# A change to a kernel

A Trainium2 kernel in raw Bass. Each change is traced through the code before it is run; then its result is given, and at the end why.

## The inputs

From the reference program:

~~~python
kernel_name = 'mk_rec_standalone_d1_rec_r8_ef249e'
_drawn_inputs = setup_inputs
def setup_inputs(seed: int=0):
    np.random.seed(seed)
    _w = jnp.asarray
    def _rec_inputs():
        import jax
        import jax.numpy as jnp
        _rk = jax.random.key(seed)
        r_q = -9.80646e-05 + 1.00041 * jax.random.normal(jax.random.fold_in(_rk, 1), (2048, 128), jnp.float32)
        r_k = -9.97791e-05 + 0.999858 * jax.random.normal(jax.random.fold_in(_rk, 2), (2048, 200, 128), jnp.float32)
        r_mask = jax.random.randint(jax.random.fold_in(_rk, 3), (2048, 200), 0, 2, jnp.int32)
        return (r_q, r_k, r_mask)
    r_q, r_k, r_mask = _rec_inputs()
    def _L0_rec_setup():
        import jax, jax.numpy as jnp
        import numpy as np
        B, L, D, H = (512, 200, 128, 64)
        NEG = -1000000000.0
        key = jax.random.key(seed)
        ks = jax.random.split(key, 6)
        q = jax.random.normal(ks[0], (B, D), dtype=jnp.float32)
        k = jax.random.normal(ks[1], (B, L, D), dtype=jnp.float32)
        mask = jax.random.randint(ks[2], (B, L), 0, 2, dtype=jnp.int32)
        W1 = jax.random.normal(ks[3], (4 * D, H), dtype=jnp.float32) * (1.0 / np.sqrt(4 * D))
        b1 = jnp.zeros((H,), dtype=jnp.float32)
        alpha = jnp.full((1,), 0.25, dtype=jnp.float32)
        W2 = jax.random.normal(ks[4], (H, 1), dtype=jnp.float32) * (1.0 / np.sqrt(H))
        b2 = jnp.zeros((1,), dtype=jnp.float32)
        return {'q': q, 'k': k, 'mask': mask, 'W1': W1, 'b1': b1, 'alpha': alpha, 'W2': W2, 'b2': b2}
    _L0_rec_all = _L0_rec_setup()
    _L0_rec_in = {k: v for k, v in _L0_rec_all.items() if k in ('W1', 'b1', 'alpha', 'W2', 'b2')}
    del _L0_rec_all
    return {'r_q': r_q, 'r_k': r_k, 'r_mask': r_mask, 'L0_rec_W1': _L0_rec_in['W1'], 'L0_rec_b1': _L0_rec_in['b1'], 'L0_rec_alpha': _L0_rec_in['alpha'], 'L0_rec_W2': _L0_rec_in['W2'], 'L0_rec_b2': _L0_rec_in['b2']}
def setup_inputs(seed=0):
    import zlib
    import numpy as np
    out = dict(_drawn_inputs(seed))
    spreads = {'L0_rec_b1': (0.0, 0.275)}
    factors = {}
    for name, (base, spread) in spreads.items():
        noise = np.random.default_rng([zlib.crc32(name.encode()), seed]).standard_normal(out[name].shape)
        drawn = base * np.exp(spread * noise) if base else spread * noise
        out[name] = jnp.asarray(drawn.astype(out[name].dtype))
    for name, factor in factors.items():
        out[name] = (out[name] * factor).astype(out[name].dtype)
    return out
~~~

## The kernel

This version passes the check below.

~~~python
from contextlib import ExitStack
import concourse.bass as bass
from concourse import mybir
F32 = mybir.dt.float32
I32 = mybir.dt.int32
ALU = mybir.AluOpType
ACT = mybir.ActivationFunctionType
AX_X = mybir.AxisListType.X
P = 128
B, L, D, H = 2048, 200, 128, 64
SUB = 16
KP = P // SUB
J = L // KP
TILES = B // SUB
GT = 4
GROUPS = TILES // GT
SLOTS = 10
LAG = 6
AHEAD = SLOTS - LAG - 1
STEPS = TILES + LAG + 2
QUADS = 4
QP = P // QUADS
HALF_Q = QP // 2
BQ = SUB // QUADS
CD = D // QP
HALVES = 2
PAIRS = 4
TBUF = 3
CUTS = [0, 6, 12, 18, J]
HEAD_J = 12
HSETS = 3
NEG = -1000000000.0
def ge(eng, sem, value):
    if value > 0:
        eng.wait_ge(sem, value)
def attention_pooling(nc, r_q, r_k, r_mask, W1, b1, alpha, W2, b2, out):
    k_tiles = r_k.rearrange("(n b) (i j) d -> n (b i) (j d)", b=SUB, i=KP)
    mask_rows = r_mask.rearrange("(g s c w) l -> g c s w l", s=GT, c=QUADS, w=BQ)
    out_rows = out.rearrange("(g s c w) d -> g c s w d", s=GT, c=QUADS, w=BQ)
    q_rows = r_q.rearrange("(t y a w) d -> a y t (w d)", y=QP, a=QUADS, w=BQ)
    w1_rows = W1.rearrange("(f x) h -> x f h", x=QP)
    probs_dram = nc.dram_tensor("probs_scratch", [2, P, L], F32, kind="Internal").ap()
    probs_tiles = probs_dram.rearrange("x (c h s w) (i j) -> x h s c (w i) j", c=QUADS, h=2, s=GT, i=KP)[:, 0]
    with ExitStack() as ctx:
        def sb(name, shape, dt=F32):
            return ctx.enter_context(nc.sbuf_tensor(name, shape, dt))
        def ps(name, shape):
            return ctx.enter_context(nc.psum_tensor(name, shape, F32))
        def sem(name):
            return ctx.enter_context(nc.semaphore(name))
        keys = sb("keys", [P, SLOTS, J * D])
        keysT = sb("keysT", [P, TBUF, J * P])
        weff = sb("weff", [P, 2, BQ, CD, H])
        act = sb("act", [P, HALVES, QUADS, L])
        masks = sb("masks", [P, 2, L], I32)
        logits = sb("logits", [P, L])
        expd = sb("expd", [P, 2, L])
        probs_k = sb("probs_k", [P, 2, GT, J])
        pool_w = sb("pool_w", [P, 2, J, SUB])
        parts = sb("parts", [P, GT, D])
        pooled = sb("pooled", [P, 2, D])
        neg_max = sb("neg_max", [P, 1])
        exp_sum = sb("exp_sum", [P, 2])
        inv_sum = sb("inv_sum", [P, 2])
        own_b = sb("own_b", [P, SUB])
        quad_b = sb("quad_b", [P, SUB])
        place = sb("place", [P, GT, P])
        neg = sb("neg", [P, L])
        nshift = sb("nshift", [P, GROUPS])
        qX = sb("qX", [P, TILES, BQ, CD])
        wq = sb("wq", [P, CD, H])
        wk = sb("wk", [P, CD, H])
        al = sb("al", [P, 1])
        al1 = sb("al1", [P, 1])
        sgn2 = sb("sgn2", [P, 1])
        sgn = sb("sgn", [P, 1])
        wp = sb("wp", [P, CD, H])
        b1s = sb("b1s", [P, 1])
        b1c = sb("b1c", [P, 1])
        b2c = sb("b2c", [P, 1])
        w2c = sb("w2c", [P, 1])
        w2win = sb("w2win", [P, 2 * HALF_Q - 2])
        biast = sb("biast", [P, TILES, HALVES, QUADS])
        hP = ps("hP", [P, 6, 512])
        scoreP = ps("scoreP", [P, 512])
        poolP = ps("poolP", [P, 512])
        keys_in = [sem(f"keys_in{x}") for x in range(SLOTS)]
        mask_in = [sem(f"mask_in{x}") for x in range(2)]
        q_in = sem("q_in")
        w1_in = sem("w1_in")
        params_in = sem("params_in")
        consts_base = sem("consts_base")
        consts_done = sem("consts_done")
        zeroed = sem("zeroed")
        fold = sem("fold")
        qx_done = sem("qx_done")
        bias_mm = sem("bias_mm")
        bias_done = sem("bias_done")
        shift_mm = sem("shift_mm")
        keysT_done = sem("keysT_done")
        weffq_done = sem("weffq_done")
        weff_done = sem("weff_done")
        main_done = sem("main_done")
        t_done = sem("t_done")
        act_done = sem("act_done")
        score_done = sem("score_done")
        logits_ready = sem("logits_ready")
        scores_read = sem("scores_read")
        max_done = sem("max_done")
        exp_done = sem("exp_done")
        inv_done = sem("inv_done")
        probs_out = sem("probs_out")
        probs_in = [sem(f"probs_in{x}") for x in range(2 * GT)]
        poolw_done = sem("poolw_done")
        part_done = sem("part_done")
        parts_done = sem("parts_done")
        pooled_done = sem("pooled_done")
        pooled_moved = sem("pooled_moved")
        out_done = [sem(f"out_done{x}") for x in range(2)]
        w1 = act[:].rearrange("p k a l -> p (k a l)")[:, 0:4 * CD * H].rearrange("p (f c h) -> p f c h", f=4, c=CD)
        bias = keysT[:, 2, 0:TILES * HALVES * QUADS].rearrange("p (n k a) -> p n k a", k=HALVES, a=QUADS)
        q_sb = keys[:, SLOTS - 1, 0:B // P * D]
        block = ctx.enter_context(nc.Block())
        @block.sync
        def _(sp):
            def load_keys(n):
                sp.dma_start(keys[:, n % SLOTS, :], k_tiles[n]).then_inc(keys_in[n % SLOTS], 16)
            def load_mask(g):
                for c in range(QUADS):
                    sp.dma_start(masks[QP * c:QP * c + HALF_Q, g % 2, :],
                                 mask_rows[g, c]).then_inc(mask_in[g % 2], 16)
            sp.dma_start(al[:], alpha.rearrange("(a b) -> a b", b=1).broadcast_to([P, 1])).then_inc(params_in, 16)
            sp.dma_start(b2c[:], b2.rearrange("(a b) -> a b", b=1).broadcast_to([P, 1])).then_inc(params_in, 16)
            for r in range(2):
                sp.dma_start(b1c[H * r:H * r + H, :], b1.rearrange("(a b) -> a b", b=1)).then_inc(params_in, 16)
                sp.dma_start(w2c[H * r:H * r + H, :], W2).then_inc(params_in, 16)
            for a in range(QUADS):
                sp.dma_start(q_sb[QP * a:QP * a + QP, :].rearrange("y (t e) -> y t e", e=BQ * D),
                             q_rows[a]).then_inc(q_in, 16)
            for a in range(QUADS):
                sp.dma_start(w1[QP * a:QP * a + QP].rearrange("x f c h -> x (f c) h"),
                             w1_rows).then_inc(w1_in, 16)
            load_keys(0)
            for n in range(1, SLOTS):
                if n == 3:
                    sp.wait_ge(zeroed, 1)
                    load_mask(0)
                    load_mask(1)
                if n == SLOTS - 1:
                    sp.wait_ge(qx_done, 1)
                load_keys(n)
            for n in range(STEPS):
                if SLOTS <= n + AHEAD < TILES:
                    sp.wait_ge(part_done, n + AHEAD - SLOTS + 1)
                    load_keys(n + AHEAD)
                g = n // GT - 1
                if n % GT == 1 and 0 <= g < GROUPS - 2:
                    sp.wait_ge(scores_read, g + 1)
                    load_mask(g + 2)
                if n % GT == 0 and 0 <= g < GROUPS:
                    sp.wait_ge(exp_done, g + 1)
                    ge(sp, poolw_done, (g - 1) * GT)
                    sp.dma_start(probs_dram[g % 2], expd[:, g % 2, :]).then_inc(probs_out, 16)
                    sp.wait_ge(probs_out, (g + 1) * 16)
                    for t in range(GT):
                        sp.dma_start(probs_k[:, g % 2, t, :], probs_tiles[g % 2, t]
                                     ).then_inc(probs_in[GT * (g % 2) + t], 16)
                m = n - 1 - LAG
                if m % GT == GT - 1 and 0 <= m < TILES:
                    g = m // GT
                    sp.wait_ge(pooled_moved, g + 1)
                    for c in range(QUADS):
                        sp.dma_start(out_rows[g, c], pooled[QP * c:QP * c + HALF_Q, g % 2, :]
                                     ).then_inc(out_done[g % 2], 16)
            for x in range(2):
                sp.wait_ge(out_done[x], 16 * QUADS * (GROUPS // 2))
        @block.gpsimd
        def _(pool):
            g_ = nc.gpsimd
            def weights(n):
                ge(pool, weff_done, n)
                ge(pool, main_done, PAIRS * (n - 1))
                g_.tensor_tensor(weff[:, n % 2, :, :, :], qX[:, n, :, :].unsqueeze(3).broadcast_to([P, BQ, CD, H]),
                                 wp[:].unsqueeze(1).broadcast_to([P, BQ, CD, H]), ALU.mult
                                 ).then_inc(weffq_done, 1)
                pool.wait_ge(weffq_done, n + 1)
                g_.tensor_tensor(weff[:, n % 2, :, :, :], weff[:, n % 2, :, :, :],
                                 wk[:].unsqueeze(1).broadcast_to([P, BQ, CD, H]), ALU.add
                                 ).then_inc(weff_done, 1)
            g_.memset(own_b[:], 1.0).then_inc(consts_base, 1)
            g_.memset(quad_b[:], 0.0).then_inc(consts_base, 1)
            g_.memset(place[:], 0.0).then_inc(consts_base, 1)
            pool.wait_ge(fold, 7)
            pool.wait_ge(qx_done, 1)
            weights(0)
            pool.wait_ge(consts_base, 3)
            g_.affine_select(out=own_b[:], in_=own_b[:], compare_op=ALU.is_ge, fill=0.0, base=0,
                             pattern=[[-KP, SUB]], channel_multiplier=1).then_inc(consts_base, 1)
            pool.wait_ge(consts_base, 4)
            g_.affine_select(out=own_b[:], in_=own_b[:], compare_op=ALU.is_ge, fill=0.0, base=KP - 1,
                             pattern=[[KP, SUB]], channel_multiplier=-1).then_inc(consts_base, 1)
            for c in range(QUADS):
                pool.wait_ge(consts_base, 5 + c)
                g_.affine_select(out=quad_b[:], in_=quad_b[:], compare_op=ALU.not_equal, fill=1.0,
                                 base=-QP * c, pattern=[[-1, SUB]], channel_multiplier=1
                                 ).then_inc(consts_base, 1)
            pool.wait_ge(consts_base, 5 + QUADS)
            for t in range(GT):
                g_.tensor_copy(place[:, t, :].rearrange("p (c z) -> p c z", c=QUADS)[:, :, BQ * t:BQ * t + BQ],
                               quad_b[:].rearrange("p (c w) -> p c w", c=QUADS)).then_inc(consts_done, 1)
            for n in range(STEPS):
                if n + 1 < TILES:
                    weights(n + 1)
                m = n + 1 - LAG
                if 0 <= m < TILES:
                    g, t = m // GT, m % GT
                    pool.wait_ge(probs_in[GT * (g % 2) + t], (g // 2 + 1) * 16)
                    ge(pool, part_done, m - 1)
                    g_.tensor_tensor(pool_w[:, m % 2, :, :],
                                     probs_k[:, g % 2, t, :].unsqueeze(2).broadcast_to([P, J, SUB]),
                                     own_b[:].unsqueeze(1).broadcast_to([P, J, SUB]), ALU.mult
                                     ).then_inc(poolw_done, 1)
        @block.scalar
        def _(act_e):
            a_ = nc.scalar
            def scale_pair(p):
                if not 0 <= p < PAIRS * TILES:
                    return
                n, k, pair = p // PAIRS, p // 2 % 2, p % 2
                act_e.wait_ge(main_done, p + 1)
                if pair == 0:
                    ge(act_e, score_done, HALVES * (n - 1) + k + 1)
                for a in (2 * pair, 2 * pair + 1):
                    a_.activation(act[:, k, a, :], hP[:, 2 * (p % HSETS) + a % 2, 0:L], ACT.Identity,
                                  bias=biast[:, n, k, a:a + 1], scale=al[:]).then_inc(t_done, 1)
            def fill(g):
                a_.activation(logits[:], neg[:], ACT.Identity, bias=nshift[:, g:g + 1]).then_inc(logits_ready, 1)
            a_.preload_act_table(ACT.Exp)
            act_e.wait_ge(bias_done, QUADS + 1)
            for n in range(STEPS):
                m = n - 1 - LAG
                if 0 <= m < TILES:
                    act_e.wait_ge(part_done, m + 1)
                    ge(act_e, pooled_done, m // GT)
                    a_.activation(parts[:, m % GT, :], poolP[:, 0:D], ACT.Copy).then_inc(parts_done, 1)
                scale_pair(PAIRS * n - 1)
                scale_pair(PAIRS * n)
                if n == 0:
                    act_e.wait_ge(fold, 11)
                    fill(0)
                g = n // GT - 1
                if n % GT == 0 and 0 <= g < GROUPS:
                    act_e.wait_ge(max_done, g + 1)
                    ge(act_e, probs_out, (g - 1) * 16)
                    ge(act_e, inv_done, g - 1)
                    a_.activation(expd[:, g % 2, :], logits[:], ACT.Exp, bias=neg_max[:],
                                  accum_out=exp_sum[:, g % 2:g % 2 + 1]).then_inc(exp_done, 1)
                    if g + 1 < GROUPS:
                        act_e.wait_ge(exp_done, g + 1)
                        fill(g + 1)
                if m % GT == GT - 1 and 0 <= m < TILES:
                    g = m // GT
                    act_e.wait_ge(pooled_done, g + 1)
                    act_e.wait_ge(inv_done, g + 1)
                    ge(act_e, out_done[g % 2], g // 2 * 16 * QUADS)
                    a_.activation(pooled[:, g % 2, :], poolP[:, D:2 * D], ACT.Copy,
                                  scale=inv_sum[:, g % 2:g % 2 + 1]).then_inc(pooled_moved, 1)
                scale_pair(PAIRS * n + 1)
                scale_pair(PAIRS * n + 2)
        @block.vector
        def _(dve):
            v_ = nc.vector
            def transpose_piece(n, piece):
                if n >= TILES:
                    return
                if piece == 0:
                    dve.wait_ge(keys_in[n % SLOTS], (n // SLOTS + 1) * 16)
                    ge(dve, main_done, PAIRS * (n + 1 - TBUF))
                j0, j1 = CUTS[piece:piece + 2]
                v_.transpose(keysT[:, n % TBUF, j0 * D:j1 * D], keys[:, n % SLOTS, j0 * D:j1 * D]).then_inc(keysT_done, 1)
            def activate(p):
                if not 0 <= p < PAIRS * TILES:
                    return
                k, pair = p // 2 % 2, p % 2
                dve.wait_ge(t_done, 2 * p + 2)
                bank = 2 * (p % HSETS)
                v_.tensor_tensor(act[:, k, 2 * pair:2 * pair + 2, :], hP[:, bank:bank + 2, 0:L],
                                 act[:, k, 2 * pair:2 * pair + 2, :], ALU.max).then_inc(act_done, 1)
            def mask_scores(g):
                dve.wait_ge(score_done, HALVES * GT * (g + 1))
                dve.wait_ge(logits_ready, g + 1)
                dve.wait_ge(mask_in[g % 2], (g // 2 + 1) * (16 * QUADS))
                v_.copy_predicated(logits[:].rearrange("p (i j) -> p i j", i=KP),
                                   masks[:, g % 2, :].rearrange("p (i j) -> p i j", i=KP),
                                   scoreP[:, 0:L].rearrange("p (j i) -> p i j", i=KP)
                                   ).then_inc(scores_read, 1)
                dve.wait_ge(scores_read, g + 1)
                ge(dve, exp_done, g)
                v_.tensor_reduce(neg_max[:], logits[:], AX_X, ALU.max, negate=True).then_inc(max_done, 1)
            v_.memset(masks[:].rearrange("p a l -> p (a l)"), 0).then_inc(zeroed, 1)
            v_.memset(scoreP[:], 0.0)
            v_.memset(poolP[:], 0.0)
            v_.memset(w2win[:], 0.0).then_inc(zeroed, 1)
            v_.memset(neg[:], NEG).then_inc(zeroed, 1)
            dve.wait_ge(q_in, 16 * QUADS)
            v_.transpose(qX[:].rearrange("p (t y) w c -> p t (w c) y", y=QP), q_sb).then_inc(qx_done, 1)
            dve.wait_ge(w1_in, 16 * QUADS)
            dve.wait_ge(params_in, 6 * 16)
            v_.tensor_scalar(sgn2[:], al[:], 1.0, 2.0, ALU.is_le, ALU.mult).then_inc(fold, 1)
            v_.tensor_tensor(wq[:], w1[:, 0, :, :], w1[:, 2, :, :], ALU.add).then_inc(fold, 1)
            v_.tensor_tensor(wk[:], w1[:, 1, :, :], w1[:, 2, :, :], ALU.subtract).then_inc(fold, 1)
            dve.wait_ge(fold, 1)
            v_.tensor_scalar(sgn[:], sgn2[:], 1.0, None, ALU.subtract).then_inc(fold, 1)
            dve.wait_ge(fold, 4)
            v_.tensor_scalar(wk[:], wk[:], sgn[:], None, ALU.mult).then_inc(fold, 1)
            v_.tensor_scalar(wp[:], w1[:, 3, :, :], sgn[:], None, ALU.mult).then_inc(fold, 1)
            v_.tensor_scalar(wq[:], wq[:], sgn[:], None, ALU.mult).then_inc(fold, 1)
            v_.tensor_scalar(b1s[:], b1c[:], sgn[:], None, ALU.mult).then_inc(fold, 1)
            v_.tensor_scalar(al1[:], al[:], 1.0, None, ALU.subtract).then_inc(fold, 1)
            dve.wait_ge(zeroed, 2)
            for r in range(2):
                mm = v_.tensor_scalar(w2win[H * r:H * r + H, HALF_Q - 2 + r:HALF_Q - 1 + r], w2c[H * r:H * r + H, :],
                                      sgn[H * r:H * r + H, :], None, ALU.mult)
            mm.then_inc(fold, 1)
            for piece in range(2):
                transpose_piece(0, piece)
            dve.wait_ge(bias_mm, 1)
            dve.wait_ge(fold, 9)
            for a in range(QUADS):
                v_.tensor_scalar(bias[:, :, :, a], hP[:, a, 0:TILES * HALVES].rearrange("p (n k) -> p n k", k=HALVES),
                                 b1s[:], None, ALU.add).then_inc(bias_done, 1)
            dve.wait_ge(bias_done, QUADS)
            v_.tensor_scalar(biast[:], bias[:], al1[:], None, ALU.mult).then_inc(bias_done, 1)
            for piece in range(2, 4):
                transpose_piece(0, piece)
            dve.wait_ge(shift_mm, 1)
            v_.tensor_scalar(nshift[:], scoreP[:, 0:GROUPS], b2c[:], -1.0, ALU.add, ALU.mult).then_inc(fold, 1)
            for piece in range(2):
                transpose_piece(1, piece)
            for n in range(STEPS):
                g = n // GT - 1
                group = n % GT == 0 and 0 <= g < GROUPS
                transpose_piece(n + 1, 2)
                activate(PAIRS * n - 1)
                transpose_piece(n + 1, 3)
                activate(PAIRS * n)
                if group:
                    mask_scores(g)
                transpose_piece(n + 2, 0)
                activate(PAIRS * n + 1)
                if group:
                    dve.wait_ge(exp_done, g + 1)
                    ge(dve, pooled_moved, g - 1)
                    v_.reciprocal(inv_sum[:, g % 2:g % 2 + 1], exp_sum[:, g % 2:g % 2 + 1]).then_inc(inv_done, 1)
                transpose_piece(n + 2, 1)
                activate(PAIRS * n + 2)
        @block.tensor
        def _(pe):
            t_ = nc.tensor
            def pair_block(p, c):
                n, k, pair = p // PAIRS, p // 2 % 2, p % 2
                kT = keysT[:, n % TBUF, :].rearrange("p (j c y) -> p j c y", j=J, c=CD)
                for a in (2 * pair, 2 * pair + 1):
                    for r in range(2):
                        w = 2 * k + r
                        mm = t_.matmul(hP[H * r:H * r + H, 2 * (p % HSETS) + a % 2, 0:L],
                                       weff[QP * a:QP * a + QP, n % 2, w, c, :],
                                       kT[QP * a:QP * a + QP, :, c, KP * w:KP * w + KP],
                                       start=(c == 0), stop=(c == CD - 1))
                return mm
            def first_layer(p):
                begins = p < PAIRS * TILES
                if begins:
                    if p % PAIRS == 0:
                        pe.wait_ge(keysT_done, (len(CUTS) - 1) * (p // PAIRS + 1))
                        pe.wait_ge(weff_done, p // PAIRS + 1)
                    ge(pe, act_done, p - HSETS + 1)
                for c in range(CD // 2):
                    if p > 0:
                        mm = pair_block(p - 1, c + CD // 2)
                        if c == CD // 2 - 1:
                            mm.then_inc(main_done, 1)
                    if begins:
                        pair_block(p, c)
            def second_layer(n, k):
                pe.wait_ge(act_done, PAIRS * n + 2 * k + 2)
                if n == 0 and k == 0:
                    pe.wait_ge(fold, 11)
                if n % GT == 0 and k == 0:
                    ge(pe, scores_read, n // GT)
                t = HALVES * (n % GT) + k
                for a in range(QUADS):
                    mm = t_.matmul(scoreP[QP * a:QP * a + HALF_Q, 0:L],
                                   w2win[:, HALF_Q - 2 - 2 * t:2 * HALF_Q - 2 - 2 * t],
                                   act[:, k, a, :], start=(t == 0), stop=(t == HALVES * GT - 1))
                mm.then_inc(score_done, 1)
            def pool_keys(m, j0, j1):
                if j0 == 0:
                    pe.wait_ge(poolw_done, m + 1)
                    ge(pe, parts_done, m)
                    ge(pe, pooled_moved, m // GT)
                for j in range(j0, j1):
                    c = j % QUADS
                    mm = t_.matmul(poolP[QP * c:QP * c + SUB, 0:D], pool_w[:, m % 2, j, :],
                                   keys[:, m % SLOTS, j * D:(j + 1) * D], start=(j < QUADS), stop=(j + QUADS >= J))
                if j1 == J:
                    mm.then_inc(part_done, 1)
            def add_parts(g):
                pe.wait_ge(consts_done, GT)
                pe.wait_ge(parts_done, GT * (g + 1))
                for t in range(GT):
                    mm = t_.matmul(poolP[:, D:2 * D], place[:, t, :], parts[:, t, :], start=(t == 0),
                                   stop=(t == GT - 1))
                mm.then_inc(pooled_done, 1)
            pe.wait_ge(fold, 7)
            pe.wait_ge(qx_done, 1)
            q_cols = qX[:].rearrange("p n (k r) c -> p r c n k", r=2)
            for c in range(CD):
                for a in range(QUADS):
                    for r in range(2):
                        mm = t_.matmul(hP[H * r:H * r + H, a, 0:TILES * HALVES], wq[QP * a:QP * a + QP, c, :],
                                       q_cols[QP * a:QP * a + QP, r, c], start=(c == 0), stop=(c == CD - 1))
            mm.then_inc(bias_mm, 1)
            pe.wait_ge(fold, 10)
            pe.wait_ge(bias_done, QUADS)
            by_group = bias[:].rearrange("p (g s) k a -> p s k a g", s=GT)
            for s in range(GT):
                for k in range(HALVES):
                    t = HALVES * s + k
                    for a in range(QUADS):
                        mm = t_.matmul(scoreP[QP * a:QP * a + HALF_Q, 0:GROUPS],
                                       w2win[:, HALF_Q - 2 - 2 * t:2 * HALF_Q - 2 - 2 * t], by_group[:, s, k, a, :],
                                       start=(t == 0), stop=(t == HALVES * GT - 1))
            mm.then_inc(shift_mm, 1)
            for n in range(STEPS):
                m = n - LAG
                late = n > LAG and m % GT == 0
                if n < TILES:
                    first_layer(PAIRS * n)
                    first_layer(PAIRS * n + 1)
                if n == TILES:
                    first_layer(PAIRS * n)
                if late and m <= TILES:
                    add_parts(m // GT - 1)
                if 0 <= m < TILES and not late:
                    pool_keys(m, 0, HEAD_J)
                if 0 <= n - 1 < TILES:
                    second_layer(n - 1, 1)
                if n < TILES:
                    first_layer(PAIRS * n + 2)
                    first_layer(PAIRS * n + 3)
                if 0 <= m < TILES:
                    pool_keys(m, 0 if late else HEAD_J, J)
                if n < TILES:
                    second_layer(n, 0)
_INS = ["r_q", "r_k", "r_mask", "L0_rec_W1", "L0_rec_b1", "L0_rec_alpha", "L0_rec_W2", "L0_rec_b2"]
def kernel(**inputs):
    import numpy as np
    import concourse.bacc as bacc
    from concourse.bass_utils import run_bass_kernel_spmd
    nc = bacc.Bacc("TRN2", target_bir_lowering=False, num_devices=1)
    arrays, args = {}, []
    for name in _INS:
        a = np.ascontiguousarray(inputs[name])
        arrays[f"in_{name}"] = a
        args.append(nc.dram_tensor(f"in_{name}", a.shape, mybir.dt.from_np(a.dtype), kind="ExternalInput").ap())
    args.append(nc.dram_tensor("out_rows", (B, D), F32, kind="ExternalOutput").ap())
    attention_pooling(nc, *args)
    r = run_bass_kernel_spmd(nc, [arrays], core_ids=[0])
    return r.results[0]["out_rows"]
~~~

## The check

Each version is built for the chip and then run in the instruction-level simulator with its race detector on. The run must end, and the outputs must be finite and agree with the reference within bounds. A version can fail by a data race, a semaphore race, a deadlock, NaN or inf, wrong values, a read of memory that it has not written, or a refusal by the build. The simulator fills memory that was never written with NaN and refuses most reads of bytes that still belong to an earlier tile. The race detector takes semaphore waits and drains, with what follows from them, as order. Queue order serves between TensorE's matmuls and transposes, except in the row-tile case below; on another engine it does not order a compute instruction's write after an earlier compute instruction's read, whatever the distance. It also counts as data races, when nothing orders them, two engines on one PSUM bank and 32-partition quadrant, reads included; two matmuls from different row tiles of one tiling mode into one bank and quadrant; and two Pool instructions in which different Q7 cores both read or both write the same 16 partitions, the cores being counted from each operand's start partition. A wait on an engine's compute instruction covers its earlier compute instructions. Most reads of SBUF or PSUM bytes last written under another tensor's name are refused, padding included.

## Change 1, to the kernel above

~~~diff
--- before.py
+++ after.py
@@ -1,3 +1,4 @@
+import math
 from contextlib import ExitStack
 import concourse.bass as bass
 from concourse import mybir
@@ -27,8 +28,15 @@
 PAIRS = 4
 TBUF = 3
 CUTS = [0, 6, 12, 18, J]
+PIECES = len(CUTS) - 1
+LOAD_CUT = [0, 9, 18, J]
+LOADS = len(LOAD_CUT) - 1
+LANES = 4
 HEAD_J = 12
 HSETS = 3
+BLOCK = 256
+BLOCK_AT = 65
+STEP_LEN = 392
 NEG = -1000000000.0
 def ge(eng, sem, value):
     if value > 0:
@@ -84,7 +92,9 @@
         hP = ps("hP", [P, 6, 512])
         scoreP = ps("scoreP", [P, 512])
         poolP = ps("poolP", [P, 512])
-        keys_in = [sem(f"keys_in{x}") for x in range(SLOTS)]
+        keys_in = [[sem(f"keys_in{y}_{x}") for x in range(LOADS)] for y in range(LANES)]
+        block_begun = sem("block_begun")
+        head_done = sem("head_done")
         mask_in = [sem(f"mask_in{x}") for x in range(2)]
         q_in = sem("q_in")
         w1_in = sem("w1_in")
@@ -120,11 +130,140 @@
         w1 = act[:].rearrange("p k a l -> p (k a l)")[:, 0:4 * CD * H].rearrange("p (f c h) -> p f c h", f=4, c=CD)
         bias = keysT[:, 2, 0:TILES * HALVES * QUADS].rearrange("p (n k a) -> p n k a", k=HALVES, a=QUADS)
         q_sb = keys[:, SLOTS - 1, 0:B // P * D]
+        begun = []
         block = ctx.enter_context(nc.Block())
+        @block.tensor
+        def _(pe):
+            t_ = nc.tensor
+            waits, sent, blocks, step = 0, BLOCK_AT, 0, (0, 0)
+            def wait(sem, value):
+                nonlocal waits
+                if value > 0:
+                    pe.wait_ge(sem, value)
+                    waits += 1
+            def matmul(*args, **flags):
+                nonlocal waits, sent
+                sent += waits // 2 + 4
+                waits = 0
+                return t_.matmul(*args, **flags)
+            def in_new_block():
+                nonlocal blocks
+                new = sent // BLOCK > blocks
+                blocks = sent // BLOCK
+                if new and SLOTS - AHEAD <= step[0] < TILES:
+                    begun.append(step[0] + (sent - step[1]) / STEP_LEN)
+                    return True
+                return False
+            def pair_block(p, c):
+                n, k, pair = p // PAIRS, p // 2 % 2, p % 2
+                kT = keysT[:, n % TBUF, :].rearrange("p (j c y) -> p j c y", j=J, c=CD)
+                for a in (2 * pair, 2 * pair + 1):
+                    for r in range(2):
+                        w = 2 * k + r
+                        mm = matmul(hP[H * r:H * r + H, 2 * (p % HSETS) + a % 2, 0:L],
+                                       weff[QP * a:QP * a + QP, n % 2, w, c, :],
+                                       kT[QP * a:QP * a + QP, :, c, KP * w:KP * w + KP],
+                                       start=(c == 0), stop=(c == CD - 1))
+                        if r == 0 and a % 2 == 0 and in_new_block():
+                            mm.then_inc(block_begun, 1)
+                return mm
+            def first_layer(p):
+                begins = p < PAIRS * TILES
+                if begins:
+                    if p % PAIRS == 0:
+                        wait(keysT_done, PIECES * (p // PAIRS + 1))
+                        wait(weff_done, p // PAIRS + 1)
+                    wait(act_done, p - HSETS + 1)
+                for c in range(CD // 2):
+                    if p > 0:
+                        mm = pair_block(p - 1, c + CD // 2)
+                        if c == CD // 2 - 1:
+                            mm.then_inc(main_done, 1)
+                    if begins:
+                        pair_block(p, c)
+            def second_layer(n, k):
+                wait(act_done, PAIRS * n + 2 * k + 2)
+                if n == 0 and k == 0:
+                    wait(fold, 11)
+                if n % GT == 0 and k == 0:
+                    wait(scores_read, n // GT)
+                t = HALVES * (n % GT) + k
+                for a in range(QUADS):
+                    mm = matmul(scoreP[QP * a:QP * a + HALF_Q, 0:L],
+                                   w2win[:, HALF_Q - 2 - 2 * t:2 * HALF_Q - 2 - 2 * t],
+                                   act[:, k, a, :], start=(t == 0), stop=(t == HALVES * GT - 1))
+                    if a == 0 and in_new_block():
+                        mm.then_inc(block_begun, 1)
+                mm.then_inc(score_done, 1)
+            def pool_keys(m, j0, j1):
+                if j0 == 0:
+                    wait(poolw_done, m + 1)
+                    wait(parts_done, m)
+                    wait(pooled_moved, m // GT)
+                for j in range(j0, j1):
+                    c = j % QUADS
+                    mm = matmul(poolP[QP * c:QP * c + SUB, 0:D], pool_w[:, m % 2, j, :],
+                                   keys[:, m % SLOTS, j * D:(j + 1) * D], start=(j < QUADS), stop=(j + QUADS >= J))
+                    if c == 1 and in_new_block():
+                        mm.then_inc(block_begun, 1)
+                mm.then_inc(part_done if j1 == J else head_done, 1)
+            def add_parts(g):
+                wait(consts_done, GT)
+                wait(parts_done, GT * (g + 1))
+                for t in range(GT):
+                    mm = matmul(poolP[:, D:2 * D], place[:, t, :], parts[:, t, :], start=(t == 0),
+                                   stop=(t == GT - 1))
+                mm.then_inc(pooled_done, 1)
+            wait(fold, 7)
+            wait(qx_done, 1)
+            q_cols = qX[:].rearrange("p n (k r) c -> p r c n k", r=2)
+            for c in range(CD):
+                for a in range(QUADS):
+                    for r in range(2):
+                        mm = matmul(hP[H * r:H * r + H, a, 0:TILES * HALVES], wq[QP * a:QP * a + QP, c, :],
+                                       q_cols[QP * a:QP * a + QP, r, c], start=(c == 0), stop=(c == CD - 1))
+            mm.then_inc(bias_mm, 1)
+            wait(fold, 10)
+            wait(bias_done, QUADS)
+            by_group = bias[:].rearrange("p (g s) k a -> p s k a g", s=GT)
+            for s in range(GT):
+                for k in range(HALVES):
+                    t = HALVES * s + k
+                    for a in range(QUADS):
+                        mm = matmul(scoreP[QP * a:QP * a + HALF_Q, 0:GROUPS],
+                                       w2win[:, HALF_Q - 2 - 2 * t:2 * HALF_Q - 2 - 2 * t], by_group[:, s, k, a, :],
+                                       start=(t == 0), stop=(t == HALVES * GT - 1))
+            mm.then_inc(shift_mm, 1)
+            for n in range(STEPS):
+                step = (n, sent)
+                m = n - LAG
+                late = n > LAG and m % GT == 0
+                if n < TILES:
+                    first_layer(PAIRS * n)
+                    first_layer(PAIRS * n + 1)
+                if n == TILES:
+                    first_layer(PAIRS * n)
+                if late and m <= TILES:
+                    add_parts(m // GT - 1)
+                if 0 <= m < TILES and not late:
+                    pool_keys(m, 0, HEAD_J)
+                if 0 <= n - 1 < TILES:
+                    second_layer(n - 1, 1)
+                if n < TILES:
+                    first_layer(PAIRS * n + 2)
+                    first_layer(PAIRS * n + 3)
+                if 0 <= m < TILES:
+                    pool_keys(m, 0 if late else HEAD_J, J)
+                if n < TILES:
+                    second_layer(n, 0)
         @block.sync
         def _(sp):
+            def load_part(n, x):
+                at = slice(LOAD_CUT[x] * D, LOAD_CUT[x + 1] * D)
+                sp.dma_start(keys[:, n % SLOTS, at], k_tiles[n][:, at]).then_inc(keys_in[n % LANES][x], 16)
             def load_keys(n):
-                sp.dma_start(keys[:, n % SLOTS, :], k_tiles[n]).then_inc(keys_in[n % SLOTS], 16)
+                for x in range(LOADS):
+                    load_part(n, x)
             def load_mask(g):
                 for c in range(QUADS):
                     sp.dma_start(masks[QP * c:QP * c + HALF_Q, g % 2, :],
@@ -142,6 +281,9 @@
                              w1_rows).then_inc(w1_in, 16)
             load_keys(0)
             for n in range(1, SLOTS):
+                if n > 2:
+                    for x in range(LOADS):
+                        sp.wait_ge(keys_in[(n - 2) % LANES][x], ((n - 2) // LANES + 1) * 16)
                 if n == 3:
                     sp.wait_ge(zeroed, 1)
                     load_mask(0)
@@ -149,29 +291,62 @@
                 if n == SLOTS - 1:
                     sp.wait_ge(qx_done, 1)
                 load_keys(n)
-            for n in range(STEPS):
-                if SLOTS <= n + AHEAD < TILES:
-                    sp.wait_ge(part_done, n + AHEAD - SLOTS + 1)
-                    load_keys(n + AHEAD)
-                g = n // GT - 1
-                if n % GT == 1 and 0 <= g < GROUPS - 2:
-                    sp.wait_ge(scores_read, g + 1)
-                    load_mask(g + 2)
-                if n % GT == 0 and 0 <= g < GROUPS:
-                    sp.wait_ge(exp_done, g + 1)
-                    ge(sp, poolw_done, (g - 1) * GT)
-                    sp.dma_start(probs_dram[g % 2], expd[:, g % 2, :]).then_inc(probs_out, 16)
-                    sp.wait_ge(probs_out, (g + 1) * 16)
-                    for t in range(GT):
-                        sp.dma_start(probs_k[:, g % 2, t, :], probs_tiles[g % 2, t]
-                                     ).then_inc(probs_in[GT * (g % 2) + t], 16)
-                m = n - 1 - LAG
-                if m % GT == GT - 1 and 0 <= m < TILES:
-                    g = m // GT
-                    sp.wait_ge(pooled_moved, g + 1)
-                    for c in range(QUADS):
-                        sp.dma_start(out_rows[g, c], pooled[QP * c:QP * c + HALF_Q, g % 2, :]
-                                     ).then_inc(out_done[g % 2], 16)
+            def first_at(place):
+                return sum(at < place for at in begun)
+            def write_probs(g):
+                sp.wait_ge(exp_done, g + 1)
+                ge(sp, poolw_done, (g - 1) * GT)
+                sp.dma_start(probs_dram[g % 2], expd[:, g % 2, :]).then_inc(probs_out, 16)
+            def read_probs(g):
+                sp.wait_ge(probs_out, (g + 1) * 16)
+                for t in range(GT):
+                    sp.dma_start(probs_k[:, g % 2, t, :], probs_tiles[g % 2, t]
+                                 ).then_inc(probs_in[GT * (g % 2) + t], 16)
+            def write_out(g):
+                sp.wait_ge(pooled_moved, g + 1)
+                for c in range(QUADS):
+                    sp.dma_start(out_rows[g, c], pooled[QP * c:QP * c + HALF_Q, g % 2, :]
+                                 ).then_inc(out_done[g % 2], 16)
+            write_at = [first_at(GT * (g + 1) + 0.5) for g in range(GROUPS)]
+            mask_at = [first_at(GT * (g + 1) + 2.0) for g in range(GROUPS)]
+            out_at = [first_at(GT * (g + 1) + LAG + 0.7) for g in range(GROUPS)]
+            last = len(begun)
+            part = SLOTS * LOADS
+            for b, at in enumerate(begun):
+                sp.wait_ge(block_begun, b + 1)
+                for g in range(GROUPS):
+                    if write_at[g] == b:
+                        write_probs(g)
+                for y in range(LOADS):
+                    n, x = part // LOADS, part % LOADS
+                    m = n - SLOTS
+                    many = (math.floor(at) + AHEAD + 1) * LOADS - part > LOADS
+                    early = x == 0 and m % GT > 0
+                    free_at = m + LAG + 0.45 if early else m + LAG + 0.96
+                    if n >= TILES or at < free_at or (y == LOADS - 1 and not many):
+                        break
+                    if early:
+                        sp.wait_ge(head_done, m + 1 - m // GT)
+                    else:
+                        sp.wait_ge(part_done, m + 1)
+                    load_part(n, x)
+                    part += 1
+                for g in range(GROUPS):
+                    if write_at[g] == b:
+                        read_probs(g)
+                    if mask_at[g] == b and g + 2 < GROUPS:
+                        sp.wait_ge(scores_read, g + 1)
+                        load_mask(g + 2)
+                    if out_at[g] == b:
+                        write_out(g)
+            assert part == TILES * LOADS
+            for g in range(GROUPS):
+                if write_at[g] == last:
+                    write_probs(g)
+                    read_probs(g)
+            for g in range(GROUPS):
+                if out_at[g] == last:
+                    write_out(g)
             for x in range(2):
                 sp.wait_ge(out_done[x], 16 * QUADS * (GROUPS // 2))
         @block.gpsimd
@@ -273,8 +448,10 @@
             def transpose_piece(n, piece):
                 if n >= TILES:
                     return
+                for x in range(LOADS):
+                    if LOAD_CUT[x] < CUTS[piece + 1] and CUTS[piece] < LOAD_CUT[x + 1]:
+                        dve.wait_ge(keys_in[n % LANES][x], (n // LANES + 1) * 16)
                 if piece == 0:
-                    dve.wait_ge(keys_in[n % SLOTS], (n // SLOTS + 1) * 16)
                     ge(dve, main_done, PAIRS * (n + 1 - TBUF))
                 j0, j1 = CUTS[piece:piece + 2]
                 v_.transpose(keysT[:, n % TBUF, j0 * D:j1 * D], keys[:, n % SLOTS, j0 * D:j1 * D]).then_inc(keysT_done, 1)
@@ -354,105 +531,6 @@
                     v_.reciprocal(inv_sum[:, g % 2:g % 2 + 1], exp_sum[:, g % 2:g % 2 + 1]).then_inc(inv_done, 1)
                 transpose_piece(n + 2, 1)
                 activate(PAIRS * n + 2)
-        @block.tensor
-        def _(pe):
-            t_ = nc.tensor
-            def pair_block(p, c):
-                n, k, pair = p // PAIRS, p // 2 % 2, p % 2
-                kT = keysT[:, n % TBUF, :].rearrange("p (j c y) -> p j c y", j=J, c=CD)
-                for a in (2 * pair, 2 * pair + 1):
-                    for r in range(2):
-                        w = 2 * k + r
-                        mm = t_.matmul(hP[H * r:H * r + H, 2 * (p % HSETS) + a % 2, 0:L],
-                                       weff[QP * a:QP * a + QP, n % 2, w, c, :],
-                                       kT[QP * a:QP * a + QP, :, c, KP * w:KP * w + KP],
-                                       start=(c == 0), stop=(c == CD - 1))
-                return mm
-            def first_layer(p):
-                begins = p < PAIRS * TILES
-                if begins:
-                    if p % PAIRS == 0:
-                        pe.wait_ge(keysT_done, (len(CUTS) - 1) * (p // PAIRS + 1))
-                        pe.wait_ge(weff_done, p // PAIRS + 1)
-                    ge(pe, act_done, p - HSETS + 1)
-                for c in range(CD // 2):
-                    if p > 0:
-                        mm = pair_block(p - 1, c + CD // 2)
-                        if c == CD // 2 - 1:
-                            mm.then_inc(main_done, 1)
-                    if begins:
-                        pair_block(p, c)
-            def second_layer(n, k):
-                pe.wait_ge(act_done, PAIRS * n + 2 * k + 2)
-                if n == 0 and k == 0:
-                    pe.wait_ge(fold, 11)
-                if n % GT == 0 and k == 0:
-                    ge(pe, scores_read, n // GT)
-                t = HALVES * (n % GT) + k
-                for a in range(QUADS):
-                    mm = t_.matmul(scoreP[QP * a:QP * a + HALF_Q, 0:L],
-                                   w2win[:, HALF_Q - 2 - 2 * t:2 * HALF_Q - 2 - 2 * t],
-                                   act[:, k, a, :], start=(t == 0), stop=(t == HALVES * GT - 1))
-                mm.then_inc(score_done, 1)
-            def pool_keys(m, j0, j1):
-                if j0 == 0:
-                    pe.wait_ge(poolw_done, m + 1)
-                    ge(pe, parts_done, m)
-                    ge(pe, pooled_moved, m // GT)
-                for j in range(j0, j1):
-                    c = j % QUADS
-                    mm = t_.matmul(poolP[QP * c:QP * c + SUB, 0:D], pool_w[:, m % 2, j, :],
-                                   keys[:, m % SLOTS, j * D:(j + 1) * D], start=(j < QUADS), stop=(j + QUADS >= J))
-                if j1 == J:
-                    mm.then_inc(part_done, 1)
-            def add_parts(g):
-                pe.wait_ge(consts_done, GT)
-                pe.wait_ge(parts_done, GT * (g + 1))
-                for t in range(GT):
-                    mm = t_.matmul(poolP[:, D:2 * D], place[:, t, :], parts[:, t, :], start=(t == 0),
-                                   stop=(t == GT - 1))
-                mm.then_inc(pooled_done, 1)
-            pe.wait_ge(fold, 7)
-            pe.wait_ge(qx_done, 1)
-            q_cols = qX[:].rearrange("p n (k r) c -> p r c n k", r=2)
-            for c in range(CD):
-                for a in range(QUADS):
-                    for r in range(2):
-                        mm = t_.matmul(hP[H * r:H * r + H, a, 0:TILES * HALVES], wq[QP * a:QP * a + QP, c, :],
-                                       q_cols[QP * a:QP * a + QP, r, c], start=(c == 0), stop=(c == CD - 1))
-            mm.then_inc(bias_mm, 1)
-            pe.wait_ge(fold, 10)
-            pe.wait_ge(bias_done, QUADS)
-            by_group = bias[:].rearrange("p (g s) k a -> p s k a g", s=GT)
-            for s in range(GT):
-                for k in range(HALVES):
-                    t = HALVES * s + k
-                    for a in range(QUADS):
-                        mm = t_.matmul(scoreP[QP * a:QP * a + HALF_Q, 0:GROUPS],
-                                       w2win[:, HALF_Q - 2 - 2 * t:2 * HALF_Q - 2 - 2 * t], by_group[:, s, k, a, :],
-                                       start=(t == 0), stop=(t == HALVES * GT - 1))
-            mm.then_inc(shift_mm, 1)
-            for n in range(STEPS):
-                m = n - LAG
-                late = n > LAG and m % GT == 0
-                if n < TILES:
-                    first_layer(PAIRS * n)
-                    first_layer(PAIRS * n + 1)
-                if n == TILES:
-                    first_layer(PAIRS * n)
-                if late and m <= TILES:
-                    add_parts(m // GT - 1)
-                if 0 <= m < TILES and not late:
-                    pool_keys(m, 0, HEAD_J)
-                if 0 <= n - 1 < TILES:
-                    second_layer(n - 1, 1)
-                if n < TILES:
-                    first_layer(PAIRS * n + 2)
-                    first_layer(PAIRS * n + 3)
-                if 0 <= m < TILES:
-                    pool_keys(m, 0 if late else HEAD_J, J)
-                if n < TILES:
-                    second_layer(n, 0)
 _INS = ["r_q", "r_k", "r_mask", "L0_rec_W1", "L0_rec_b1", "L0_rec_alpha", "L0_rec_W2", "L0_rec_b2"]
 def kernel(**inputs):
     import numpy as np
~~~

### Trace

1. Hunks in order.
 - Constants: `PIECES`, `LOAD_CUT = [0, 9, 18, J]`, `LOADS` = 3, `LANES = 4`, `BLOCK`, `BLOCK_AT`, `STEP_LEN`.
 - Semaphores: `keys_in` goes from 10 (one per slot) to 4 x 3 (lane, part); `block_begun` and `head_done` are new.
 - The tensor block moves ahead of sync, with counting wrappers and a Python list `begun`; `block_begun` and `head_done` increments are added.
 - Sync: each tile is loaded in three parts; the prologue has new waits; the step loop becomes a loop over `begun`.
 - Vector: `transpose_piece` waits per part and lane. The old tensor block goes.

2. Moved tensor block. The matmul order, start and stop flags and operands are the same as before. `wait` keeps the `value > 0` guard. Every old wait is present: `keysT_done`, `weff_done`, `act_done`, `scores_read`, `poolw_done`, `parts_done`, `pooled_moved`, `consts_done`, `fold`, `qx_done`, `bias_done`. Do two increments fall on one matmul? `block_begun` goes on r == 0, a even, while `main_done` takes the last matmul (r = 1, a odd). In the second layer it is a == 0 against a = 3. In pooling it is c == 1, against j = 11 (c = 3) and j = 24 (c = 0). No clash.

3. `head_done` arithmetic. Heads are issued for every m that is not late. m = 0 sits at n = 6, and `n > LAG` is false, so it has a head; m = 4, 8, ... have none. Heads through m number m + 1 - m // 4. At m = 5 that is 5 (0, 1, 2, 3, 5), and `m + 1 - m // GT` gives 5. `early` excludes m % 4 == 0, so the formula is used only where it holds.

4. Does an early part 0 overwrite keys still in use? It writes j 0 to 8 of slot m % 10, and the head covers j 0 to 11. The tail reads j 12 to 24, which are other bytes. DVE's transposes of tile m were finished for PE step m, through `keysT_done`. Parts 1 and 2 take `part_done` m + 1. The SBUF writes are ordered.

5. Pacing. A step has 64 + 25 + 8 = 97 matmuls, or 388 units plus one to three for waits; a late step adds 16 or so. That is about 1.54 blocks of 256 per step, with two parts a block and three when `many`: at least 3.08 parts against 3 needed. Tile 127 has m = 117 and is allowed from 123.96; `begun` runs on to step 127, about six blocks more, so `part == TILES * LOADS` should hold. First trip: part 30 is tile 10, m = 0, free_at 6.96, and `begun` starts at step 7.

6. Can SP and PE block each other? The part wait on `part_done` m + 1 concerns PE step m + 6, at or before the current step, while the tile written is four steps ahead. `write_probs(g)` at 4(g+1) + 0.5 waits for exp g, which needs tiles up to about 4g + 5, loaded near 4g + 2. `read_probs(g)` comes in the same block, before about 4g + 5.2, and the part waits ahead of it need at most pooling m = 4g - 2, which does not use group g. `write_out(g)` at 4(g+1) + 6.7 follows `add_parts(g)` at step 4g + 10. For g = 31 the probabilities come after the loop, then the outputs of g = 30 and 31. No cycle appears.

7. The split waits in DVE. Pieces 0-6, 6-12, 12-18, 18-25 against parts 0-9, 9-18, 18-25: piece 0 waits x0, piece 1 waits x0 and x1, piece 2 waits x1, piece 3 waits x2. Complete for every byte.

8. Lanes: tiles n and n + 4 share `keys_in[n % 4][x]`. Are the increments of n + 4 always after those of n? In the main loop tile n is issued after head or part m = n - 10, at PE step n - 4. That step began with `keysT_done` 4(n - 3), so tile n - 4 was transposed and its waits passed. Tile 12 follows m = 2, step 8, tile 8. This closes.

9. The same question in the prologue, by hand. `if n > 2:` waits for tile n - 2.
 - n = 1 and n = 2: no wait; tiles 0, 1 and 2 are in flight.
 - n = 3: waits for tile 1 (lane 1), then `zeroed`; loads masks and tile 3.
 - n = 4: waits for tile 2 (lane 2); loads tile 4 on lane 0.
 - n = 5: waits for tile 3, loads tile 5 on lane 1, whose tile 1 was waited for.
 - n = 6: waits lane 0 at 32, tiles 0 and 4 together.
 No SP wait names tile 0 before tile 4 is issued on the same three semaphores. `zeroed` is DVE's first memset and says nothing of tile 0.

10. Does another line order them? DVE waits `keys_in[0][x] >= 16` for tile 0 only after q, W1 and the folding, and signals nothing to SP in between that SP needs for tile 4. So `keys_in[0][x] >= 16` can be met by a mix of increments from tile 0 and tile 4. The Trainium skill, DMA: Bandwidth & Descriptors, warns of this case: two DMAs in flight on one semaphore can fill each other's count, and completion is not FIFO per issuing engine.

11. A counterpoint. The same page calls the increment a strongly ordered write on its SDMA engine. All these parts span 128 partitions, so k = 16, and tile 1's full count would on the chip mean that tile 0's data has landed. The check, however, takes as order semaphore waits and drains and what follows from them; its words on queue order grant it to TensorE alone. Whether a wait on a later DMA covers an earlier one of the same queue is not settled by the printed lines. If it does, tile 1's wait at n = 3 covers tile 0 and the suspicion falls away.

12. Semaphore totals grow by four. No SBUF or PSUM tensor grows. The slices `keys[:, slot, at]` and `k_tiles[n][:, at]` match in shape, 128 x 1152 or 896.

13. Weighing: everything in the main loop closes. The one open place is tile 0 against tile 4 in the prologue, present on every build, since no wait stands between them. The forecast is a semaphore race on `keys_in[0][x]`, with a pass possible if DMA queue order is credited.

Verdict before the run: it fails with a semaphore race (chance of passing: 39 in 100).

### Result

The version deadlocked.

~~~text
DeadlockException: Deadlock detected!
simulate(): machine quiescent with 44 timeline(s) still parked — deadlock:
  core 0 I-14238: parked on SemWait { wait: SyncWait { sync_type: semaphore, id: 112, ant_name: Some("block_begun"), wait_mode: sem_ge_imm, wait_value: Some(1), wait_reg: None }, receive_overhead_ns: 0 }
  core 0 I-15762: parked on SemWait { wait: SyncWait { sync_type: semaphore, id: 140, ant_name: Some("probs_in0"), wait_mode: sem_ge_imm, wait_value: Some(16), wait_reg: None }, receive_overhead_ns: 35 }
  core 0 I-16845: parked on SemWait { wait: SyncWait { sync_type: semaphore, id: 130, ant_name: Some("main_done"), wait_mode: sem_ge_imm, wait_value: Some(26), wait_reg: None }, receive_overhead_ns: 8 }
  core 0 I-19410: parked on SemWait { wait: SyncWait { sync_type: semaphore, id: 131, ant_name: Some("t_done"), wait_mode: sem_ge_imm, wait_value: Some(52), wait_reg: None }, receive_overhead_ns: 7 }
  core 0 I-623: parked on SemWait { wait: SyncWait { sync_type: semaphore, id: 148, ant_name: Some("poolw_done"), wait_mode: sem_ge_imm, wait_value: Some(1), wait_reg: None }, receive_overhead_ns: 29 }
[cut]
~~~

## Trying a fix

PE is parked on `poolw_done` 1, pooling of tile 0 at step 6; Pool on `probs_in0` 16; SP on `block_begun` 1. ACT (`main_done` 26) and DVE (`t_done` 52) wait behind PE; the message is cut after these. `in_new_block` records nothing before step SLOTS - AHEAD = 7, so `write_at[0]` = `first_at(4.5)` = 0 names a block beyond the pooling that needs `probs_in0`. Trace step 6 missed this cycle. Repair: a recorded block after 4.5 and before step 6's pooling; recording from step GT supplies it and keeps the pacing. Steps 9 and 10 also stand: tile 4's increments on `keys_in[0][x]` follow neither tile 0's nor DVE's wait, since `n > 2` skips tile 0. `n > 1` makes SP wait for it.

~~~diff
--- before.py
+++ after.py
@@ -151,5 +151,5 @@
                 new = sent // BLOCK > blocks
                 blocks = sent // BLOCK
-                if new and SLOTS - AHEAD <= step[0] < TILES:
+                if new and GT <= step[0] < TILES:
                     begun.append(step[0] + (sent - step[1]) / STEP_LEN)
                     return True
@@ -282,5 +282,5 @@
             load_keys(0)
             for n in range(1, SLOTS):
-                if n > 2:
+                if n > 1:
                     for x in range(LOADS):
                         sp.wait_ge(keys_in[(n - 2) % LANES][x], ((n - 2) // LANES + 1) * 16)
~~~

Steps 4 and 5 each send about 290 units, over one block of 256, so a block at or after 4.5 begins before step 6's pooling. Group 0's exponentials need only prologue tiles. Earlier entries load nothing, because part 30 is held until 6.96, so the part total stays. SP's wait for tile 0 comes before tile 4 on lane 0. The main risk is a race in the untested later loop that the deadlock hid. Chance of passing: 83 in 100.

The patched version passed the check.

The run confirms that `GT <= step[0] < TILES` cures the deadlock; the patched version was not run on a chip. The wait from `n > 1` was not tested alone. It is more order than the chip needs: "follow neither tile 0's" is false there, as trace step 11 shows, so trace step 10 does not stand. It gives up the overlap of tiles 0 and 2 in the prologue. Pacing and early part loads stay.

## Why change 1 failed

The rule comes from the code: each `block_begun` increment has to precede the first PE wait that needs what it releases, and the first one did not. SP does nothing in its loop before that increment, and the loop issues the probabilities as well as the loads.

The kernel before the change was safe because SP reached `n % GT == 0` at its own n = 4, gated by `exp_done` alone. The failing version's waits are circular in the code itself, so a chip would hang too (not run).

The trace in hindsight. Step 6 went wrong. It put `read_probs(g)` "before about 4g + 5.2" for every g, though step 5 had just written that "`begun` starts at step 7". For g = 0 the two cannot both hold, and step 3 had placed the head of m = 0 at n = 6. So "No cycle appears" in step 6 and "everything in the main loop closes" in step 13 are both false.

Steps 9, 10 and 13 put the forecast on tiles 0 and 4 sharing `keys_in[0][x]`. The failing run named no race there, and the patched version added a wait, so its pass does not decide the point. For the chip, step 11's counterpoint does: every part has k = 16, the increment is a strongly ordered write, and SP waits for tile 1's full counts at n = 3, before tile 4 is issued. Tile 4's increments therefore follow those of tile 0, and the mix that step 10 feared cannot arise. Step 13's "no wait stands between them" is false for the same reason. The lack of FIFO completion that step 10 cites is shown on the Trainium skill's DMA page by a k = 1 DMA behind a k = 16 one, which is not this case.

To carry over. When one engine's work is re-paced by signals from another engine, find the step of each signal and check that no wait the signaller meets earlier depends on work behind that signal; try the first signal and the first group, not just the general formula.
